# A change to a kernel

A Trainium2 kernel in raw Bass. Each change is traced through the code before it is run; then its result is given, and at the end why.

## The inputs

The reference program's inputs, by name, type and shape:

~~~text
x: float32 [64, 64, 512]
cond_1024: float32 [64, 256]
L0_cond_W3: float32 [256, 512]
L0_cond_b3: float32 [512]
L0_cond_W2: float32 [512, 512]
L0_cond_b2: float32 [512]
L0_ffn_W_base: float32 [512, 512]
L0_ffn_b_base: float32 [512]
L0_ffn_A_s: float32 [512, 16]
L0_ffn_B_s: float32 [16, 512]
L0_ffn_A_r: float32 [6, 512, 16]
L0_ffn_B_r: float32 [6, 16, 512]
L0_ffn_W_router: float32 [512, 6]
L0_ffn_b_router: float32 [6]
~~~

## The kernel

This version passes the check below. Parts that the changes do not touch are left out, as marked.

~~~python
import concourse.bass as bass
from concourse import mybir
from contextlib import ExitStack
def adaln_ffn(nc, x, cond, W3, b3, W2, b2, W_base, b_base, A_s, B_s, A_r, B_r, W_router, b_router, out):
    F32 = mybir.dt.float32
    F32R = mybir.dt.float32r
    ALU = mybir.AluOpType
    ACT = mybir.ActivationFunctionType
    AX = mybir.AxisListType
    P = 128
    B, N, D = x.shape
    Q = cond.shape[1]
    E, _, R = A_r.shape
    KC = D // P
    QC = Q // P
    TG = 512
    TT = TG // P
    BG = TG // N
    NG = B * N // TG
    S = 32
    NQ = P // S
    ONE = E
    SH = 16
    RO = 32
    WARM_LOAD, WARM_W3, WARM_Q = 8, 1, 2
    PAIRED = 4
    PAIRS = (NG - PAIRED) // 2
    assert ONE < SH and SH + R <= RO and RO + E * R == P and TT == KC and NG % 2 == 0 and NG > PAIRED
    x_groups = x.rearrange("b n d -> (b n) d").rearrange("(g t p) d -> g p t d", t=TT, p=P)
    x_quarters = x.rearrange("b n d -> (b n) d").rearrange("(g b i) (q f) -> g q i b f", b=TG // S, i=S, q=NQ)
    out_groups = out.rearrange("b n d -> (b n) d").rearrange("(g t p) d -> g p t d", t=TT, p=P)
    ctx = ExitStack()
    with ctx:
        def sb(name, shape, dt=F32):
            return ctx.enter_context(nc.sbuf_tensor(name, shape, dt))
        def bank(name):
            return ctx.enter_context(nc.psum_tensor(name, [P, 512], F32))
        def sem(name):
            return ctx.enter_context(nc.semaphore(name))
# ... lines 40 to 42 left out
        xs = [sb(f"xs{i}", [P, KC, TG]) for i in range(2)]
        x_hi = sb("x_hi", [P, 8, TG], F32R)
# ... lines 45 to 51 left out
        W2_hi = sb("W2_hi", [P, KC, D], F32R)
        W2_lo = sb("W2_lo", [P, KC, D], F32R)
# ... lines 54 to 60 left out
        with ExitStack() as beginning:
            def early(name, shape, dt=F32):
                return beginning.enter_context(nc.sbuf_tensor(name, shape, dt))
# ... lines 64 to 82 left out
        condT = sb("condT", [P, KC + QC * B])
        qT = sb("qT", [P, KC, B])
# ... lines 85 to 87 left out
        earlier = sb("earlier", [P, E, E])
# ... lines 89 to 95 left out
        w_nat = sb("w_nat", [P, TT, S])
        wT_first = sb("wT", [P, P])[:, :]
        wT_second = Wu_f[:, 0:P]
        UP_TILES = (2, 0, 1, 3)
        m2_ps = [bank(f"m2_ps{t}") for t in range(TT)]
        m1_ps = [bank(f"m1_ps{m}") for m in range(KC - 1)] + [m2_ps[2]]
        hT = bank("hT")
        x_third = xs[0][:, KC - 1, :]
        HEAD_ORDER = (0, 1, 3, 2)
        q_ps = m1_ps
        head_ps = [m2_ps[0], m2_ps[1], m2_ps[3], hT]
        m1_pair, hT_of, m2_of, up_order = [], [hT] * PAIRED, [m2_ps] * PAIRED, [UP_TILES] * PAIRED
        front, back = [m1_ps[0], m1_ps[1], m1_ps[2], hT], [m2_ps[t] for t in UP_TILES]
        for p in range(PAIRS):
            m1_pair.append((front, back))
            hT_of += [front[0], back[0]]
            m2_of += [[front[1], front[2], front[3], back[1]], [back[2], back[3], front[0], front[1]]]
            up_order += [range(TT)] * 2
            front, back = [front[2], front[3], back[1], back[0]], [back[2], back[3], front[0], front[1]]
# ... lines 115 to 120 left out
        W2_loaded = [sem(f"W2_loaded{c}") for c in range(KC)]
        Wb_loaded, Wd_loaded, Wu_loaded = sem("Wb_loaded"), sem("Wd_loaded"), sem("Wu_loaded")
        bias_loaded = sem("bias_loaded")
        idle_ready = sem("idle_ready")
        zeroed, ident_ready, const_ready = sem("zeroed"), sem("ident_ready"), sem("const_ready")
        bias_ready = sem("bias_ready")
        condT_done, condT_copied, q_done, qT_ready = sem("condT_done"), sem("condT_copied"), sem("q_done"), sem("qT_ready")
        W2_hi_ready, Wb_hi_ready, Wd_hi_ready, Wu_hi_ready = sem("W2_hi_ready"), sem("Wb_hi_ready"), sem("Wd_hi_ready"), sem("Wu_hi_ready")
        W2_lo_ready, Wb_lo_ready, Wd_lo_ready, Wu_lo_ready = sem("W2_lo_ready"), sem("Wb_lo_ready"), sem("Wd_lo_ready"), sem("Wu_lo_ready")
        vsum_head_ready, x_third_ready = sem("vsum_head_ready"), sem("x_third_ready")
        xT_ready, vsum_ready, x1_sum_ready, x1_full_ready = sem("xT_ready"), sem("vsum_ready"), sem("x1_sum_ready"), sem("x1_full_ready")
        x1_hi_ready, x1_lo_ready = sem("x1_hi_ready"), sem("x1_lo_ready")
        m1_done, y_full_ready, y_hi_ready, y_lo_ready = sem("m1_done"), sem("y_full_ready"), sem("y_hi_ready"), sem("y_lo_ready")
        h_done = sem("h_done")
        h_head_ready, logit_ready, expo_ready, gate_step = sem("h_head_ready"), sem("logit_ready"), sem("expo_ready"), sem("gate_step")
        w_ready, wT_ready = sem("w_ready"), sem("wT_ready")
        gates_spread = sem("gates_spread")
        x1_lo_pool_ready, V_step, V_hi_ready, V_lo_ready = sem("x1_lo_pool_ready"), sem("V_step"), sem("V_hi_ready"), sem("V_lo_ready")
        pair_turned, pair_vsum_ready, pair_sum_ready, pool_full_ready = sem("pair_turned"), sem("pair_vsum_ready"), sem("pair_sum_ready"), sem("pool_full_ready")
# ... lines 140 to 144 left out
        GATE_STEPS = 10
        block = ctx.enter_context(nc.Block())
        def per_batch(ap):
            return ap.rearrange("p (b n) -> p b n", n=N)
        def nth(g, par, unit):
            return (g + par) * (unit // 2)
        def cond_cols(k):
            return slice(k * (B + KC), k * (B + KC) + B)
        def turned(g, c):
            return KC * (g - 1) + c + 1
        CHUNKS = ((0, 0), (1, 0), (1, 2), (0, 2), (0, 1), (0, 3), (1, 1), (1, 3))
        BY_SCALAR = (((0, 0), (1, 2), (0, 1)), ((0, 0), (0, 1), (1, 1)))
        OPERANDS = ((("x11", 0), ("T1", 0), ("x22", 0), ("T2", 0), ("T3", 0), ("x21", 0), ("T4", 0),
# ... lines 158 to 160 left out
        COMBOS = (("T1", 0), ("T2", 0), ("T3", 0), ("T4", 0), ("T1", 1), ("T2", 1), ("T3", 1), ("T4", 1))
        SLOTS = {("x11", 0): 8, ("T1", 0): 9, ("T2", 0): 10, ("x22", 0): 11, ("T3", 0): 12, ("x21", 0): 13, ("T4", 0): 0,
                 ("x11", 1): 1, ("x21", 1): 2, ("T1", 1): 3, ("T2", 1): 4, ("T3", 1): 5, ("x22", 1): 6, ("T4", 1): 7}
        PRODUCTS = {1: ("W", 0, 0, "x11", 0), 2: ("W", 2, 0, "x21", 1), 3: ("V", 2, 0, "x22", 2), 4: ("W", 2, 256, "T4", 3),
                    5: ("V", 2, 256, "T1", 3), 6: ("V", 0, 0, "T2", 2), 7: ("V", 0, 256, "T3", 0)}
        PRODUCT_ORDER = {(0, 0): (1, 2, 6, 7, 3, 5, 4), (1, 0): (1, 2, 5, 6, 7, 3, 4),
                         (0, 1): (1, 2, 6, 5, 7, 4, 3), (1, 1): (1, 2, 6, 5, 7, 4, 3)}
        assert PAIRS == 2
        USED_BY = {operand: n for n, (_, _, _, operand, _) in PRODUCTS.items()}
        ADD_ORDER = (("C11", "u2", "u4", "u3", "C22", "C12", "C21"), ("C11", "u2", "u4", "u3", "C22", "C21", "C12"))
        C_BANK = {"C11": 1, "C22": 0, "C12": 2, "C21": 3}
        Y_ORDER = ((0, 0), (1, 2), (1, 0), (0, 2), (0, 1), (1, 3), (0, 3), (1, 1))
        def nth_operand(p, name, kk):
            return len(OPERANDS[0]) * p + OPERANDS[p].index((name, kk)) + 1
        BY_VECTOR = (("x22", 1), ("T2", 1))
        def nth_by_vector(p, name, kk):
            return len(BY_VECTOR) * p + BY_VECTOR.index((name, kk)) + 1
        def wait_rest(eng, p, name, kk):
            if (name, kk) in BY_VECTOR:
                eng.wait_ge(vector_lo_ready, nth_by_vector(p, name, kk))
            else:
                by_pool = [operand for operand in OPERANDS[p] if operand not in BY_VECTOR]
                eng.wait_ge(pair_lo_ready, len(by_pool) * p + by_pool.index((name, kk)) + 1)
        def nth_combo(p, name, kk):
            return len(COMBOS) * p + COMBOS.index((name, kk)) + 1
        def nth_chunk(p, half, c):
            return len(CHUNKS) * p + CHUNKS.index((half, c)) + 1
        def by_scalar(p, i):
            return CHUNKS[i] in BY_SCALAR[p]
        def nth_by_scalar(p, half, c):
            return len(BY_SCALAR[0]) * p + BY_SCALAR[p].index((half, c)) + 1
        def nth_by_pool(p, half, c):
            n = CHUNKS.index((half, c)) + 1
            return (len(CHUNKS) - len(BY_SCALAR[0])) * p + sum(not by_scalar(p, i) for i in range(n))
        def wait_full(eng, p, half, c):
            if (half, c) in BY_SCALAR[p]:
                eng.wait_ge(act_full_ready, BG * nth_by_scalar(p, half, c))
            else:
                eng.wait_ge(pool_full_ready, nth_by_pool(p, half, c))
        def offset_by_pool(p, i):
            return p > 0 and i > 3
        def wait_offset(eng, p, half, c):
            n = nth_by_scalar(p, half, c)
            by_pool = sum(offset_by_pool(r, CHUNKS.index(chunk)) for r in range(PAIRS) for chunk in BY_SCALAR[r]
                          if nth_by_scalar(r, *chunk) <= n)
            if offset_by_pool(p, CHUNKS.index((half, c))):
                eng.wait_ge(pool_offset_ready, by_pool)
            else:
                eng.wait_ge(offset_ready, n - by_pool)
        def make_offset(eng, p, half, c, ready):
            g = PAIRED + 2 * p + half
            eng.tensor_tensor(offset[:, nth_by_scalar(p, half, c) - 1, :], sums_of(p, CHUNKS.index((half, c))),
                              qT[:, c, BG * g:BG * (g + 1)], ALU.mult).then_inc(ready, 1)
        def sums_of(p, i):
            cols = slice(400 + BG * i, 400 + BG * (i + 1))
            if p == 0:
                return m1_ps[1 if i in (4, 5) else 2][:, cols]
            if i in (1, 2, 3):
                return m1_pair[0][1][3][:, cols]
            return vsum_pair[i % 4][:, :]
        def wait_sums_read(eng, p, *places):
            for i in places:
                half, c = CHUNKS[i]
                if by_scalar(p, i):
                    wait_offset(eng, p, half, c)
                else:
                    eng.wait_ge(pair_sum_ready, nth_by_pool(p, half, c))
        def nth_product(p, mh, n):
            return 14 * p + 7 * mh + PRODUCT_ORDER[p, mh].index(n) + 1
        def nth_add(p, mh, name):
            return 14 * p + 7 * mh + ADD_ORDER[mh].index(name) + 1
        def nth_y(g, m):
            if g < PAIRED:
                return KC * g + m + 1
            p, half = divmod(g - PAIRED, 2)
            return KC * PAIRED + 8 * p + Y_ORDER.index((half, m)) + 1
        def hi_of(name, kk):
            slot = SLOTS[name, kk]
            return x_hi[:, slot, :] if slot < 8 else x_hi_more[:, slot - 8, :]
        def lo_of(name, kk):
            slot = SLOTS[name, kk]
            return x_lo[:, slot, :] if slot < 8 else x_lo_more[:, slot - 8, :]
        def tile_of(name, kk):
            return {"x11": xs[0][:, kk, :], "T1": xs[0][:, kk, :], "T2": xs[0][:, kk, :],
                    "x12": xs[1][:, kk, :], "T3": xs[1][:, kk, :], "x22": xs[1][:, 2 + kk, :],
                    "x21": xs[0][:, 2 + kk, :], "T4": xs[0][:, 2 + kk, :]}[name]
        def gate_space(g):
            if g < PAIRED:
                ps = m1_ps[2]
            else:
                ps = m1_pair[(g - PAIRED) // 2][1][3]
            h_nat = ps[:, 0:TT * S].rearrange("p (t j) -> p t j", j=S)
            small = [ps[:, TT * S + i * TT * E:TT * S + (i + 1) * TT * E].rearrange("p (t e) -> p t e", e=E) for i in range(3)]
            diff = ps[:, 256:256 + TT * E * E].rearrange("p (t e j) -> p t e j", e=E, j=E)
            return h_nat, small[0], diff, small[1], small[2]
        def wT_of(g):
            return wT_second if g > PAIRED and g % 2 == 1 else wT_first
        def spread_of(g):
            return last_spread if g == NG - 1 else gates_spread
        def gates_of(g):
            return gates_last if g == NG - 1 else gatesT[:, :]
        def load_A_r(eng, chunks):
            for k in chunks:
                eng.dma_start(Wd_f[:, k, RO:P].rearrange("p (e r) -> p e r", r=R),
                              A_r[:, k * P:(k + 1) * P, :].rearrange("e p r -> p e r")).then_inc(Wd_loaded, 16)
        @block.sync
        def _(sp):
            def load_quarters(g):
                for q in range(NQ):
                    sp.dma_start(x_quart[g % 2][q * S:(q + 1) * S, :, :], x_quarters[g][q]).then_inc(quart_loaded[g % 2], 16)
            for t in range(TT):
                sp.dma_start(x_nat[0][:, t, :], x_groups[0][:, t, :]).then_inc(head_loaded[t], 16)
            for k in range(QC):
                sp.dma_start(W3_sb[:, k, :], W3[k * P:(k + 1) * P, :]).then_inc(W3_loaded[k], 16)
            for c in range(KC):
                sp.dma_start(W2_f[:, c, :], W2.rearrange("(p c) n -> p c n", c=KC)[:, c, :]).then_inc(W2_loaded[c], 16)
            sp.dma_start(Wb_f[:, :, :], W_base.rearrange("(k p) d -> p k d", p=P)).then_inc(Wb_loaded, 16)
            sp.wait_ge(zeroed, 3)
            sp.dma_start(Wd_f[:, :, 0:E], W_router.rearrange("(k p) e -> p k e", p=P)).then_inc(Wd_loaded, 16)
            sp.dma_start(Wd_f[:, :, SH:SH + R], A_s.rearrange("(k p) r -> p k r", p=P)).then_inc(Wd_loaded, 16)
            load_A_r(sp, range(KC // 2, KC))
            load_quarters(1)
            sp.wait_ge(zeroed, 4)
            sp.dma_start(Wu_f[ONE:ONE + 1, :], b_base.rearrange("(a d) -> a d", a=1)).then_inc(Wu_loaded, 16)
            sp.dma_start(Wu_f[SH:SH + R, :], B_s).then_inc(Wu_loaded, 16)
            sp.dma_start(Wu_f[RO:P, :], B_r.rearrange("e r d -> (e r) d")).then_inc(Wu_loaded, 16)
            def store(g):
                order = list(up_order[g])
                for t in range(TT):
                    sp.wait_ge(out_ready, TT * g + 1 + max(order.index(i) for i in range(t + 1)))
                    sp.dma_start(out_groups[g][:, t, :], x_nat[g % 2][:, t, :]).then_inc(stored[g % 2], 16)
            def load_x(g):
                if g > 1:
                    sp.wait_ge(stored[g % 2], 16 * TT * (g // 2))
                sp.dma_start(x_nat[g % 2][:, :, :], x_groups[g]).then_inc(x_loaded[g % 2], 16)
            def spread_gates(g):
                sp.wait_ge(wT_ready, g + 1)
                if g == NG - 1:
                    sp.wait_ge(gates_last_ready, 1)
                elif g > 0:
                    sp.wait_ge(hw_ready, g)
                for q in range(NQ):
                    spread = wT_of(g)[q * S:q * S + E, :].unsqueeze(1).to_broadcast([E, R, P])
                    sp.dma_start(gates_of(g)[RO:P, q * P:(q + 1) * P], spread).then_inc(spread_of(g), 16)
# ... lines 305 to 340 left out
        def _(pool):
            nc.gpsimd.memset(ident[:, :], 0.0).then_inc(zeroed, 1)
            nc.gpsimd.memset(earlier[:, :, :], 1.0).then_inc(zeroed, 1)
            nc.gpsimd.memset(Wd_f[:, :, :], 0.0).then_inc(zeroed, 1)
            nc.gpsimd.memset(Wu_f[:, :], 0.0).then_inc(zeroed, 1)
            pool.wait_ge(zeroed, 2)
            nc.gpsimd.affine_select(out=ident[:, :], in_=ident[:, :], compare_op=ALU.not_equal, fill=1.0,
                                    base=0, pattern=[[-1, P]], channel_multiplier=1).then_inc(ident_ready, 1)
# ... lines 349 to 352 left out
            def scaled(tile, g, c):
                return nc.gpsimd.tensor_tensor(per_batch(tile), per_batch(tile),
                                               qT[:, c, BG * g:BG * (g + 1)].unsqueeze(2).to_broadcast([P, BG, N]), ALU.mult)
            def scale(g, c):
                pool.wait_ge(x1_sum_ready, KC * g + c + 1)
                scaled(xs[g % 2][:, c, :], g, c).then_inc(x1_full_ready, 1)
            def x1_rest_third(c):
                slot = KC + c
                pool.wait_ge(x1_hi_ready, KC * 3 + c + 1)
                nc.gpsimd.tensor_tensor(x_lo[:, slot, :], xs[1][:, c, :], x_hi[:, slot, :].bitcast(F32),
                                        ALU.subtract).then_inc(x1_lo_pool_ready, 1)
            def W_rest(lo, full, hi, ready):
                nc.gpsimd.tensor_tensor(lo, full, hi.bitcast(F32), ALU.subtract).then_inc(ready, 1)
            for n, c in enumerate(HEAD_ORDER):
                if n == 2:
                    pool.wait_ge(qT_ready, KC)
                    pool.wait_ge(x1_sum_ready, 3)
                    scaled(x_third, 0, KC - 1).then_inc(x_third_ready, 1)
                pool.wait_ge(W2_hi_ready, n + 1)
                W_rest(W2_lo[:, c, :], W2_f[:, c, :], W2_hi[:, c, :], W2_lo_ready)
            pool.wait_ge(Wd_hi_ready, 1)
            W_rest(Wd_lo[:, :, :], Wd_f[:, :, :], Wd_hi[:, :, :], Wd_lo_ready)
            for k in range(KC):
                pool.wait_ge(Wb_hi_ready, k + 1)
                W_rest(Wb_lo[:, k, :], Wb_f[:, k, :], Wb_hi[:, k, :], Wb_lo_ready)
            scale(1, 0)
            scale(1, 1)
            pool.wait_ge(Wu_hi_ready, 1)
            W_rest(Wu_lo[:, :], Wu_f[:, :], Wu_hi[:, :], Wu_lo_ready)
            for c in range(2, KC):
# ... lines 383 to 385 left out
            def V_rest(c):
                pool.wait_ge(V_hi_ready, c + 1)
                nc.gpsimd.tensor_tensor(V_lo[:, c, :], W2_f[:, c, :], V_hi[:, c, :].bitcast(F32),
                                        ALU.subtract).then_inc(V_lo_ready, 1)
            scale(2, 0)
            pool.wait_ge(W2_lo_ready, KC)
            nc.gpsimd.tensor_tensor(V1, W21, W22, ALU.add).then_inc(V_step, 1)
            scale(2, 1)
            nc.gpsimd.tensor_tensor(V3, W11, W21, ALU.subtract).then_inc(V_step, 1)
            pool.wait_ge(V_step, 2)
            nc.gpsimd.tensor_tensor(V2, V1, W11, ALU.subtract).then_inc(V_step, 1)
            pool.wait_ge(V_step, 3)
            nc.gpsimd.tensor_tensor(V4, W12, V2, ALU.subtract).then_inc(V_step, 1)
            scale(2, 2)
# ... lines 400 to 412 left out
            def prepare(p):
                def scale_pair(half, c):
                    pool.wait_ge(pair_sum_ready, nth_by_pool(p, half, c))
                    scaled(xs[half][:, c, :], PAIRED + 2 * p + half, c).then_inc(pool_full_ready, 1)
                def pool_offset(half, c):
                    pool.wait_ge(pair_vsum_ready, nth_chunk(p, half, c))
                    make_offset(nc.gpsimd, p, half, c, pool_offset_ready)
                def rest(name, kk):
                    pool.wait_ge(pair_hi_ready, nth_operand(p, name, kk))
                    nc.gpsimd.tensor_tensor(lo_of(name, kk), tile_of(name, kk), hi_of(name, kk).bitcast(F32),
                                            ALU.subtract).then_inc(pair_lo_ready, 1)
                def T1(kk):
                    wait_full(pool, p, 1, kk)
                    nc.gpsimd.tensor_tensor(tile_of("T1", kk), tile_of("x12", kk), tile_of("x11", kk),
                                            ALU.subtract).then_inc(combo_ready, 1)
                def T2(kk):
                    wait_full(pool, p, 1, 2 + kk)
                    pool.wait_ge(combo_ready, nth_combo(p, "T1", kk))
                    nc.gpsimd.tensor_tensor(tile_of("T2", kk), tile_of("x22", kk), tile_of("T1", kk),
                                            ALU.subtract).then_inc(combo_ready, 1)
                def T3(kk):
                    wait_full(pool, p, 1, 2 + kk)
                    nc.gpsimd.tensor_tensor(tile_of("T3", kk), tile_of("x22", kk), tile_of("x12", kk),
                                            ALU.subtract).then_inc(combo_ready, 1)
                def T4(kk):
                    wait_full(pool, p, 0, 2 + kk)
                    pool.wait_ge(combo_ready, nth_combo(p, "T2", kk))
                    nc.gpsimd.tensor_tensor(tile_of("T4", kk), tile_of("x21", kk), tile_of("T2", kk),
                                            ALU.subtract).then_inc(combo_ready, 1)
# ... lines 442 to 479 left out
            for p in range(PAIRS):
                prepare(p)
            pool.wait_ge(pair_turned, 8 * PAIRS)
            nc.gpsimd.memset(gates_last[0:RO, :], 1.0).then_inc(gates_last_ready, 1)
        @block.scalar
        def _(act):
# ... lines 486 to 488 left out
            act.wait_ge(ident_ready, 1)
            nc.scalar.activation(h_bias[:, :], ident[:, ONE:ONE + 1], ACT.Copy).then_inc(bias_ready, 1)
            act.wait_ge(bias_ready, 1)
            act.dma_start(h_bias[0:E, :], b_router.rearrange("(e a) -> e a", a=1)).then_inc(bias_loaded, 16)
            def x1_split(g, c):
                act.wait_ge(x1_full_ready, KC * g + c)
                nc.scalar.activation(x_hi[:, KC * (g % 2) + c, :], xs[g % 2][:, c, :], ACT.Copy).then_inc(x1_hi_ready, 1)
            def relu_bank(g, m, ps):
                nc.scalar.activation(y_hi[:, g % 2, m, :], ps[:, :], ACT.Relu, bias=b2_sb[:, m:m + 1]).then_inc(y_hi_ready, 1)
                nc.scalar.activation(ps[:, :], ps[:, :], ACT.Relu, bias=b2_sb[:, m:m + 1]).then_inc(y_full_ready, 1)
            def relu(g, m):
                act.wait_ge(m1_done, KC * g + m + 1)
                relu_bank(g, m, m1_ps[m])
            act.wait_ge(condT_done, 1)
            nc.scalar.activation(condT[:, :], m1_ps[0][:, 0:KC + QC * B], ACT.Copy).then_inc(condT_copied, 1)
            act.wait_ge(zeroed, 3)
            load_A_r(act, range(KC // 2))
            act.wait_ge(b3_loaded, 16)
            def q_relu(c):
                act.wait_ge(q_done, c + 1)
                nc.scalar.activation(qT[:, c, :], q_ps[c][:, 0:B], ACT.Relu,
                                     bias=b3_sb[:, c:c + 1]).then_inc(qT_ready, 1)
            def W2_split(c):
                act.wait_ge(W2_loaded[c], 16)
                nc.scalar.activation(W2_hi[:, c, :], W2_f[:, c, :], ACT.Copy).then_inc(W2_hi_ready, 1)
            def x1_split_head(c):
                if c == KC - 1:
                    act.wait_ge(x_third_ready, 1)
                else:
                    act.wait_ge(x1_full_ready, c + 1)
                nc.scalar.activation(x_hi[:, c, :], x_third if c == KC - 1 else head_ps[c][:, :],
                                     ACT.Copy).then_inc(x1_hi_ready, 1)
            q_relu(0)
            q_relu(1)
            W2_split(0)
            x1_split_head(0)
            q_relu(2)
            q_relu(3)
            x1_split_head(1)
            W2_split(1)
            W2_split(3)
            W2_split(2)
            x1_split_head(3)
            act.wait_ge(Wd_loaded, 16 * (2 + KC))
            nc.scalar.activation(Wd_hi[:, :, :], Wd_f[:, :, :], ACT.Copy).then_inc(Wd_hi_ready, 1)
            x1_split_head(2)
            act.wait_ge(Wb_loaded, 16)
            for k in range(KC):
                nc.scalar.activation(Wb_hi[:, k, :], Wb_f[:, k, :], ACT.Copy).then_inc(Wb_hi_ready, 1)
            act.wait_ge(bias_loaded, 16)
            def hw_split(g):
                act.wait_ge(hw_ready, g + 1)
                if g > PAIRED:
                    act.wait_ge(m2_done, TT * g)
                nc.scalar.activation(hw_hi[:, :], hT_of[g][:, :], ACT.Copy).then_inc(hw_hi_ready, 1)
            act.wait_ge(const_ready, 3)
            def head(g):
                act.wait_ge(h_done, g + 1)
                if g > 0:
                    act.wait_ge(logit_ready, g)
                for q in range(NQ):
                    nc.scalar.activation(h_head[q * S:(q + 1) * S, :], hT_of[g][0:S, q * P:(q + 1) * P], ACT.Identity,
                                         bias=h_bias[0:S, 0:1]).then_inc(h_head_ready, 1)
            def exponentials(g):
                act.wait_ge(logit_ready, g + 1)
                nc.scalar.activation(expo[:, :, :], logit[:, :, :], ACT.Exp).then_inc(expo_ready, 1)
            def V_round(c):
                nc.scalar.activation(V_hi[:, c, :], W2_f[:, c, :], ACT.Copy).then_inc(V_hi_ready, 1)
            def operand(p, name, kk):
                if name[0] == "T":
                    act.wait_ge(combo_ready, nth_combo(p, name, kk))
                else:
                    wait_full(act, p, {"x11": 0, "x21": 0, "x22": 1}[name], kk + (0 if name == "x11" else 2))
                if p > 0:
                    act.wait_ge(product_done, nth_product(p - 1, 1, USED_BY[name]))
                nc.scalar.activation(hi_of(name, kk), tile_of(name, kk), ACT.Copy).then_inc(pair_hi_ready, 1)
            def make_chunk(p, half, c):
                n = nth_by_scalar(p, half, c)
                wait_offset(act, p, half, c)
                for b in range(BG):
                    toks = slice(b * N, (b + 1) * N)
                    which = BG * (2 * p + half) + b
                    nc.scalar.activation(xs[half][:, c, toks], xs[half][:, c, toks], ACT.Identity,
                                         bias=offset[:, n - 1, b:b + 1],
                                         scale=q64[:, c, which:which + 1]).then_inc(act_full_ready, 1)
            for m in range(KC):
                relu(0, m)
            act.wait_ge(qT_ready, KC)
            nc.scalar.activation(q64[:, :, :], qT[:, :, BG * PAIRED:BG * NG], ACT.Copy, scale=float(N)).then_inc(q64_ready, 1)
            act.wait_ge(Wu_loaded, 48)
            nc.scalar.activation(Wu_hi[:, :], Wu_f[:, :], ACT.Copy).then_inc(Wu_hi_ready, 1)
            x1_split(1, 0)
            head(0)
# ... lines 582 to 628 left out
            def pair(p):
                g, more = PAIRED + 2 * p, p < PAIRS - 1
                def copy_p1(mh):
                    act.wait_ge(product_done, nth_product(p, mh, 1))
                    act.wait_ge(adds_ready, 14 * p + 7 * mh)
                    nc.scalar.activation(p1_u2, m1_pair[p][mh][0][:, :], ACT.Copy).then_inc(p1_copied, 1)
                def relu_pair(half, m):
                    mh, name = m % 2, ("C11", "C12", "C21", "C22")[2 * (m // 2) + half]
                    act.wait_ge(adds_ready, nth_add(p, mh, name))
                    relu_bank(g + half, m, m1_pair[p][mh][C_BANK[name]])
                def operand_next(name, kk):
                    if more:
                        operand(p + 1, name, kk)
# ... lines 642 to 689 left out
        def _(dve):
            nc.vector.memset(idle[:, :], 0.0).then_inc(idle_ready, 1)
            def turn_x(g, c):
                if c == 0:
                    dve.wait_ge(quart_loaded[g % 2], nth(g, g % 2, 16 * NQ))
                nc.vector.transpose(xs[g % 2][:, c, :],
                                    x_quart[g % 2][:, :, :].rearrange("p b (i c) -> p c b i", c=KC)[:, c]).then_inc(xT_ready, 1)
            def sums_of_x(g, c):
                return m1_ps[0][:, BG * c:BG * (c + 1)] if g == 3 and c >= 2 else vsum[c % 2][:, :]
            def sum_x(g, c):
                dve.wait_ge(xT_ready, turned(g, c))
                if g == 3 and c >= 2:
                    dve.wait_ge(y_lo_ready, nth_y(2, 0))
                nc.vector.tensor_reduce(sums_of_x(g, c), per_batch(xs[g % 2][:, c, :]), AX.X,
                                        ALU.add).then_inc(vsum_ready, 1)
            def add_sum(g, c):
                dve.wait_ge(vsum_ready, turned(g, c))
                nc.vector.scalar_tensor_tensor(
                    out=per_batch(xs[g % 2][:, c, :]), in0=per_batch(xs[g % 2][:, c, :]), scalar=float(N),
                    in1=sums_of_x(g, c).unsqueeze(2).to_broadcast([P, BG, N]),
                    op0=ALU.mult, op1=ALU.add).then_inc(x1_sum_ready, 1)
            def x1_rest(g, c):
                slot = KC * (g % 2) + c
                dve.wait_ge(x1_hi_ready, KC * g + c + 1)
                nc.vector.tensor_tensor(x_lo[:, slot, :], xs[g % 2][:, c, :],
                                        x_hi[:, slot, :].bitcast(F32), ALU.subtract).then_inc(x1_lo_ready, 1)
            def y_rest(g, m, ps):
                dve.wait_ge(y_full_ready, nth_y(g, m))
                nc.vector.tensor_tensor(y_lo[:, g % 2, m, :], ps[:, :],
                                        y_hi[:, g % 2, m, :].bitcast(F32), ALU.subtract).then_inc(y_lo_ready, 1)
            def sum_head(c):
                dve.wait_ge(head_turned, c + 1)
                nc.vector.tensor_reduce(vsum_head[:, c, :], per_batch(head_ps[c][:, :]), AX.X,
                                        ALU.add).then_inc(vsum_head_ready, 1)
            def add_head(c):
                dve.wait_ge(vsum_head_ready, HEAD_ORDER.index(c) + 1)
                nc.vector.scalar_tensor_tensor(
                    out=per_batch(x_third if c == KC - 1 else head_ps[c][:, :]), in0=per_batch(head_ps[c][:, :]), scalar=float(N),
                    in1=vsum_head[:, c, :].unsqueeze(2).to_broadcast([P, BG, N]),
                    op0=ALU.mult, op1=ALU.add).then_inc(x1_sum_ready, 1)
            def scale_head(c):
                dve.wait_ge(qT_ready, c + 1)
                dve.wait_ge(x1_sum_ready, HEAD_ORDER.index(c) + 1)
                nc.vector.tensor_tensor(per_batch(head_ps[c][:, :]), per_batch(head_ps[c][:, :]),
                                        qT[:, c, 0:BG].unsqueeze(2).to_broadcast([P, BG, N]),
                                        ALU.mult).then_inc(x1_full_ready, 1)
            def rest_head(c):
                dve.wait_ge(x1_hi_ready, HEAD_ORDER.index(c) + 1)
                nc.vector.tensor_tensor(x_lo[:, c, :], x_third if c == KC - 1 else head_ps[c][:, :],
                                        x_hi[:, c, :].bitcast(F32), ALU.subtract).then_inc(x1_lo_ready, 1)
            sum_head(0)
            add_head(0)
            sum_head(1)
            scale_head(0)
            add_head(1)
            scale_head(1)
            rest_head(0)
            sum_head(3)
            add_head(3)
            rest_head(1)
            sum_head(2)
            add_head(2)
            scale_head(2)
            rest_head(3)
            rest_head(2)
            dve.wait_ge(const_ready, 3)
            def rank_experts(g):
# ... lines 757 to 799 left out
            def weigh(g):
                dve.wait_ge(spread_of(g), 16 * NQ * (1 if g == NG - 1 else g + 1))
                nc.vector.scalar_tensor_tensor(out=hT_of[g][:, :], in0=hT_of[g][:, :], scalar=h_bias[:, 0:1],
                                               in1=gates_of(g), op0=ALU.add, op1=ALU.mult).then_inc(hw_ready, 1)
            def hw_rest(g):
                dve.wait_ge(hw_hi_ready, g + 1)
                nc.vector.tensor_tensor(hw_lo[:, :], hT_of[g][:, :], hw_hi[:, :].bitcast(F32),
                                        ALU.subtract).then_inc(hw_lo_ready, 1)
            def add_x(g, *places):
                for n in places:
                    t = up_order[g][n]
                    if g == 0:
                        dve.wait_ge(head_loaded[t], 16)
                    elif n == 0:
                        dve.wait_ge(x_loaded[g % 2], nth(g, g % 2, 16))
                    dve.wait_ge(m2_done, TT * g + n + 1)
                    nc.vector.tensor_tensor(x_nat[g % 2][:, t, :], m2_of[g][t][:, :], x_nat[g % 2][:, t, :],
                                            ALU.add).then_inc(out_ready, 1)
            def total(g, c):
                sum_x(g, c)
                add_sum(g, c)
            def y_rest_single(g, m):
                y_rest(g, m, m1_ps[m])
            def turn_pair(p, i):
                half, c = CHUNKS[i]
                dve.wait_ge(quart_loaded[half], nth(PAIRED + 2 * p + half, half, 16 * NQ))
                if p > 0:
                    wait_rest(dve, p - 1, "T4", c % 2)
                elif half == 1:
                    dve.wait_ge(x1_lo_pool_ready, c + 1)
                nc.vector.transpose(xs[half][:, c, :],
                                    x_quart[half][:, :, :].rearrange("p b (i c) -> p c b i", c=KC)[:, c]).then_inc(pair_turned, 1)
            def sum_pair(p, i):
                half, c = CHUNKS[i]
                if p == 0:
                    dve.wait_ge(y_lo_ready, nth_y(PAIRED - 2, 2) if i < 4 else nth_y(PAIRED - 1, 1 if i < 6 else 2))
                elif 1 <= i <= 3:
                    dve.wait_ge(y_lo_ready, nth_y(PAIRED, KC - 1))
                dve.wait_ge(pair_turned, 8 * p + i + 1)
                nc.vector.tensor_reduce(sums_of(p, i), per_batch(xs[half][:, c, :]), AX.X,
                                        ALU.add).then_inc(pair_vsum_ready, 1)
            def add_pair(p, i):
                half, c = CHUNKS[i]
                dve.wait_ge(pair_vsum_ready, 8 * p + i + 1)
                if by_scalar(p, i):
                    make_offset(nc.vector, p, half, c, offset_ready)
                else:
                    nc.vector.scalar_tensor_tensor(
                        out=per_batch(xs[half][:, c, :]), in0=per_batch(xs[half][:, c, :]), scalar=float(N),
                        in1=sums_of(p, i).unsqueeze(2).to_broadcast([P, BG, N]),
                        op0=ALU.mult, op1=ALU.add).then_inc(pair_sum_ready, 1)
            def total_pair(p, i):
                sum_pair(p, i)
                add_pair(p, i)
            def rest_pair(p, name, kk):
                dve.wait_ge(pair_hi_ready, nth_operand(p, name, kk))
                nc.vector.tensor_tensor(lo_of(name, kk), tile_of(name, kk), hi_of(name, kk).bitcast(F32),
                                        ALU.subtract).then_inc(vector_lo_ready, 1)
            def whole_pair(p, i):
                turn_pair(p, i)
                total_pair(p, i)
# ... lines 861 to 941 left out
                def add(mh, name, out, n, kept):
                    dve.wait_ge(product_done, nth_product(p, mh, n))
                    nc.vector.tensor_tensor(out, m1_pair[p][mh][PRODUCTS[n][4]][:, :], kept, ALU.add).then_inc(adds_ready, 1)
                def C_of(mh, name):
                    return m1_pair[p][mh][C_BANK[name]][:, :]
                def C11(mh):
                    dve.wait_ge(p1_copied, 2 * p + mh + 1)
                    add(mh, "C11", C_of(mh, "C11"), 2, p1_u2)
                def u_2(mh):
                    add(mh, "u2", p1_u2, 6, p1_u2)
                def u_4(mh):
                    dve.wait_ge(adds_ready, nth_add(p, mh, "u2"))
                    add(mh, "u4", u4, 5, p1_u2)
                def u_3(mh):
                    add(mh, "u3", p1_u2, 7, p1_u2)
                def C22(mh):
                    dve.wait_ge(adds_ready, nth_add(p, mh, "u4"))
                    add(mh, "C22", C_of(mh, "C22"), 7, u4)
                def C12(mh):
                    dve.wait_ge(adds_ready, nth_add(p, mh, "u4"))
                    add(mh, "C12", C_of(mh, "C12"), 3, u4)
                def C21(mh):
                    dve.wait_ge(adds_ready, nth_add(p, mh, "u3"))
                    add(mh, "C21", C_of(mh, "C21"), 4, p1_u2)
                def y_rest_pair(half, m):
                    name = ("C11", "C12", "C21", "C22")[2 * (m // 2) + half]
                    y_rest(g + half, m, m1_pair[p][m % 2][C_BANK[name]])
                def turn_next(i):
                    if more:
                        turn_pair(p + 1, i)
                def sum_next(i):
                    if more:
                        sum_pair(p + 1, i)
                def add_next(i):
                    if more:
                        add_pair(p + 1, i)
                def total_next(i):
                    sum_next(i)
                    add_next(i)
# ... lines 981 to 1053 left out
        def _(pe):
            def keep_warm(n):
                for _ in range(n):
                    nc.tensor.matmul(m2_ps[2][:, :], idle[:, 0:P], idle[:, :], start=True, stop=True)
# ... lines 1058 to 1072 left out
            def product(psum, terms, start, stop):
                for i, (lhsT, rhs) in enumerate(terms):
                    mm = nc.tensor.matmul(psum, lhsT, rhs, start=start and i == 0,
                                          stop=stop and i == len(terms) - 1)
                return mm
            def m1(g, m):
# ... lines 1079 to 1087 left out
                for k in range(KC):
                    slot = KC * (g % 2) + k
                    if m == 0 and g < 3:
                        pe.wait_ge(x1_lo_ready, KC * g + k + 1)
                    elif m == 0:
                        pe.wait_ge(x1_lo_pool_ready, k + 1)
                    mm = product(m1_ps[m][:, :], [(W2_hi[:, k, cols], x_hi[:, slot, :]),
                                                 (W2_hi[:, k, cols], x_lo[:, slot, :]),
                                                 (W2_lo[:, k, cols], x_hi[:, slot, :])], k == 0, k == KC - 1)
                mm.then_inc(m1_done, 1)
            def q(k, c):
                mm = nc.tensor.matmul(q_ps[c][:, 0:B], W3_sb[:, k, :].rearrange("p (f c) -> p c f", c=KC)[:, c],
                                      condT[:, cond_cols(k)], start=(k == 0), stop=(k == QC - 1))
                if k == QC - 1:
                    mm.then_inc(q_done, 1)
            def m1_first():
                def chunk(m, k, W, x1):
                    return nc.tensor.matmul(m1_ps[m][:, :], W[:, k, m * P:(m + 1) * P], x1[:, k, :],
                                            start=k == 0 and W is W2_hi and x1 is x_hi,
                                            stop=k == HEAD_ORDER[-1] and x1 is x_lo)
                pe.wait_ge(x1_hi_ready, 1)
                pe.wait_ge(W2_hi_ready, 1)
                for m in range(KC - 1):
                    pe.wait_ge(qT_ready, m + 1)
                    chunk(m, 0, W2_hi, x_hi)
                pe.wait_ge(W2_lo_ready, 1)
                for m in range(KC - 1):
                    chunk(m, 0, W2_lo, x_hi)
                pe.wait_ge(qT_ready, KC)
                chunk(KC - 1, 0, W2_hi, x_hi)
                chunk(KC - 1, 0, W2_lo, x_hi)
                pe.wait_ge(x1_lo_ready, 1)
                for m in range(KC):
                    chunk(m, 0, W2_hi, x_lo)
                for k in range(1, KC // 2):
                    pe.wait_ge(x1_hi_ready, k + 1)
                    pe.wait_ge(W2_hi_ready, k + 1)
                    for m in range(KC):
                        chunk(m, k, W2_hi, x_hi)
                    pe.wait_ge(W2_lo_ready, k + 1)
                    for m in range(KC):
                        chunk(m, k, W2_lo, x_hi)
                    pe.wait_ge(x1_lo_ready, k + 1)
                    for m in range(KC):
                        chunk(m, k, W2_hi, x_lo)
                for tiles in ((0, 1), (2, 3)):
                    for n, k in enumerate(HEAD_ORDER[KC // 2:], KC // 2):
                        pe.wait_ge(x1_hi_ready, n + 1)
                        pe.wait_ge(W2_lo_ready, n + 1)
                        for m in tiles:
                            chunk(m, k, W2_hi, x_hi)
                            chunk(m, k, W2_lo, x_hi)
                            pe.wait_ge(x1_lo_ready, n + 1)
                            last = chunk(m, k, W2_hi, x_lo)
                            if n == KC - 1:
                                last.then_inc(m1_done, 1)
            def m1_second():
# ... lines 1145 to 1151 left out
                for m in range(KC - 1):
                    cols = slice(m * P, (m + 1) * P)
                    for k in range(KC):
                        if m == 0:
                            pe.wait_ge(x1_lo_ready, KC + k + 1)
                        mm = product(m1_ps[m][:, :], [(W2_hi[:, k, cols], x_lo[:, KC + k, :])], False, k == KC - 1)
                    mm.then_inc(m1_done, 1)
            def h(g, k, begin=0, end=KC - 1):
                if g == 0 and k == begin:
                    pe.wait_ge(Wd_lo_ready, 1)
                pe.wait_ge(y_hi_ready, nth_y(g, k))
                product(hT_of[g][:, :], [(Wd_hi[:, k, :], y_hi[:, g % 2, k, :]),
                                        (Wd_lo[:, k, :], y_hi[:, g % 2, k, :])], k == begin, False)
                pe.wait_ge(y_lo_ready, nth_y(g, k))
                mm = product(hT_of[g][:, :], [(Wd_hi[:, k, :], y_lo[:, g % 2, k, :])], False, k == end)
                if k == end:
                    mm.then_inc(h_done, 1)
            def m2(g, t, *chunks):
                for k in chunks:
                    toks = slice(t * P, (t + 1) * P)
                    if g == 0 and t == 0:
                        pe.wait_ge(Wb_lo_ready, k + 1)
                    product(m2_of[g][t][:, :], [(y_hi[:, g % 2, k, toks], Wb_hi[:, k, :]),
                                               (y_hi[:, g % 2, k, toks], Wb_lo[:, k, :]),
                                               (y_lo[:, g % 2, k, toks], Wb_hi[:, k, :])], k == 0, False)
            def up(g, *places):
                for n in places:
                    t = up_order[g][n]
                    toks = slice(t * P, (t + 1) * P)
                    if n == 0:
                        pe.wait_ge(hw_hi_ready, g + 1)
                    product(m2_of[g][t][:, :], [(hw_hi[:, toks], Wu_hi[:, :]),
                                               (hw_hi[:, toks], Wu_lo[:, :])], False, False)
                    if n == 0:
                        pe.wait_ge(hw_lo_ready, g + 1)
                    product(m2_of[g][t][:, :], [(hw_lo[:, toks], Wu_hi[:, :])], False, True).then_inc(m2_done, 1)
            pe.wait_ge(condT_copied, 1)
            pe.wait_ge(W3_loaded[0], 16)
            q(0, 0)
            q(0, 1)
            pe.wait_ge(W3_loaded[1], 16)
            q(1, 0)
            q(1, 1)
            keep_warm(WARM_Q)
            for c in range(2, KC):
                for k in range(QC):
                    q(k, c)
            def single(g):
                if g == 0:
                    m1_first()
                else:
                    if g == 1:
                        m1_second()
                    for m in () if g == 1 else range(KC - 1):
                        m1(g, m)
                    up(g - 1, 0, 1, 2, 3)
                    m1(g, KC - 1)
                for k in range(KC - 1):
                    h(g, k)
                    if g == 0:
                        m2(g, 0, k)
                if g > 0:
                    pe.wait_ge(out_ready, TT * (g - 1) + 2)
                    m2(g, 0, 0, 1)
                h(g, KC - 1)
                if g > 0:
                    m2(g, 0, 2)
                m2(g, 0, 3)
                if g > 0:
                    pe.wait_ge(out_ready, TT * g)
                for t in range(1, TT):
                    m2(g, t, *range(KC))
                if g == 0:
                    pe.wait_ge(Wu_lo_ready, 1)
            def pair(p):
                g, last = PAIRED + 2 * p, p == PAIRS - 1
                def blocks(mh, n):
# ... lines 1229 to 1232 left out
                    for kk in range(2):
# ... lines 1234 to 1240 left out
                        mm = product(ps, [(W_hi[:, k0 + kk, cols], lo_of(operand, kk))], False, kk == 1)
                    mm.then_inc(product_done, 1)
                if p > 0:
                    pe.wait_ge(out_ready, TT * (g - 2) + 2)
# ... lines 1245 to 1313 left out
_INS = ['x', 'cond_1024', 'L0_cond_W3', 'L0_cond_b3', 'L0_cond_W2', 'L0_cond_b2', 'L0_ffn_W_base', 'L0_ffn_b_base',
        'L0_ffn_A_s', 'L0_ffn_B_s', 'L0_ffn_A_r', 'L0_ffn_B_r', 'L0_ffn_W_router', 'L0_ffn_b_router']
_OUTS = [((64, 64, 512), 'float32')]
def kernel(**inputs):
# ... lines 1318 to 1323 left out
    for name in _INS:
        a = _np.ascontiguousarray(inputs[name])
        arrays[f"in_{name}_dram"] = a
        args.append(nc.dram_tensor(f"in_{name}_dram", a.shape, _mybir.dt.from_np(a.dtype), kind="ExternalInput").ap())
    for i, (shape, dtype) in enumerate(_OUTS):
        dt = _mybir.dt.from_np(_np.dtype(dtype))
        args.append(nc.dram_tensor(f"out_{i}_dram", shape, dt, kind="ExternalOutput").ap())
# ... lines 1331 to 1334 left out
~~~

## The check

Each version is built for the chip and then run in the instruction-level simulator with its race detector on. The run must end, and the outputs must be finite and agree with the reference within bounds. A version can fail by a data race, a semaphore race, a deadlock, NaN or inf, wrong values, a read of memory that it has not written, or a refusal by the build. The simulator fills memory that was never written with NaN and refuses most reads of bytes that still belong to an earlier tile.

## Change 1, to the kernel above

~~~diff
--- before.py
+++ after.py
@@ -22,7 +22,7 @@
     ONE = E
     SH = 16
     RO = 32
-    WARM_LOAD, WARM_W3, WARM_Q = 8, 1, 2
+    WARM_LOAD, WARM_W3, WARM_Q = 8, 1, 1
     PAIRED = 4
     PAIRS = (NG - PAIRED) // 2
     assert ONE < SH and SH + R <= RO and RO + E * R == P and TT == KC and NG % 2 == 0 and NG > PAIRED
@@ -102,7 +102,8 @@
         hT = bank("hT")
         x_third = xs[0][:, KC - 1, :]
         HEAD_ORDER = (0, 1, 3, 2)
-        q_ps = m1_ps
+        q_rows_ps, q_turned_ps = m2_ps[2], m1_ps[2]
+        q_rows = xs[1][0:B, 0, :]
         head_ps = [m2_ps[0], m2_ps[1], m2_ps[3], hT]
         m1_pair, hT_of, m2_of, up_order = [], [hT] * PAIRED, [m2_ps] * PAIRED, [UP_TILES] * PAIRED
         front, back = [m1_ps[0], m1_ps[1], m1_ps[2], hT], [m2_ps[t] for t in UP_TILES]
@@ -127,6 +128,7 @@
         condT_done, condT_copied, q_done, qT_ready = sem("condT_done"), sem("condT_copied"), sem("q_done"), sem("qT_ready")
         W2_hi_ready, Wb_hi_ready, Wd_hi_ready, Wu_hi_ready = sem("W2_hi_ready"), sem("Wb_hi_ready"), sem("Wd_hi_ready"), sem("Wu_hi_ready")
         W2_lo_ready, Wb_lo_ready, Wd_lo_ready, Wu_lo_ready = sem("W2_lo_ready"), sem("Wb_lo_ready"), sem("Wd_lo_ready"), sem("Wu_lo_ready")
+        q_rows_done, q_rows_copied, W2_first_ready = sem("q_rows_done"), sem("q_rows_copied"), sem("W2_first_ready")
         vsum_head_ready, x_third_ready = sem("vsum_head_ready"), sem("x_third_ready")
         xT_ready, vsum_ready, x1_sum_ready, x1_full_ready = sem("xT_ready"), sem("vsum_ready"), sem("x1_sum_ready"), sem("x1_full_ready")
         x1_hi_ready, x1_lo_ready = sem("x1_hi_ready"), sem("x1_lo_ready")
@@ -272,7 +274,7 @@
                 sp.dma_start(x_nat[0][:, t, :], x_groups[0][:, t, :]).then_inc(head_loaded[t], 16)
             for k in range(QC):
                 sp.dma_start(W3_sb[:, k, :], W3[k * P:(k + 1) * P, :]).then_inc(W3_loaded[k], 16)
-            for c in range(KC):
+            for c in HEAD_ORDER:
                 sp.dma_start(W2_f[:, c, :], W2.rearrange("(p c) n -> p c n", c=KC)[:, c, :]).then_inc(W2_loaded[c], 16)
             sp.dma_start(Wb_f[:, :, :], W_base.rearrange("(k p) d -> p k d", p=P)).then_inc(Wb_loaded, 16)
             sp.wait_ge(zeroed, 3)
@@ -364,11 +366,14 @@
             def W_rest(lo, full, hi, ready):
                 nc.gpsimd.tensor_tensor(lo, full, hi.bitcast(F32), ALU.subtract).then_inc(ready, 1)
             for n, c in enumerate(HEAD_ORDER):
-                if n == 2:
+                if n == 3:
                     pool.wait_ge(qT_ready, KC)
                     pool.wait_ge(x1_sum_ready, 3)
                     scaled(x_third, 0, KC - 1).then_inc(x_third_ready, 1)
-                pool.wait_ge(W2_hi_ready, n + 1)
+                if n == 0:
+                    pool.wait_ge(W2_first_ready, 1)
+                else:
+                    pool.wait_ge(W2_hi_ready, n)
                 W_rest(W2_lo[:, c, :], W2_f[:, c, :], W2_hi[:, c, :], W2_lo_ready)
             pool.wait_ge(Wd_hi_ready, 1)
             W_rest(Wd_lo[:, :, :], Wd_f[:, :, :], Wd_hi[:, :, :], Wd_lo_ready)
@@ -505,8 +510,9 @@
             load_A_r(act, range(KC // 2))
             act.wait_ge(b3_loaded, 16)
             def q_relu(c):
-                act.wait_ge(q_done, c + 1)
-                nc.scalar.activation(qT[:, c, :], q_ps[c][:, 0:B], ACT.Relu,
+                act.wait_ge(q_done, 1 if c == 0 else KC)
+                q_ps = m1_ps[0][:, 0:B] if c == 0 else q_turned_ps[:, (c - 1) * B:c * B]
+                nc.scalar.activation(qT[:, c, :], q_ps, ACT.Relu,
                                      bias=b3_sb[:, c:c + 1]).then_inc(qT_ready, 1)
             def W2_split(c):
                 act.wait_ge(W2_loaded[c], 16)
@@ -519,14 +525,15 @@
                 nc.scalar.activation(x_hi[:, c, :], x_third if c == KC - 1 else head_ps[c][:, :],
                                      ACT.Copy).then_inc(x1_hi_ready, 1)
             q_relu(0)
+            x1_split_head(0)
+            act.wait_ge(q_rows_done, 1)
+            nc.scalar.activation(q_rows, q_rows_ps[0:B, :], ACT.Copy).then_inc(q_rows_copied, 1)
+            W2_split(1)
             q_relu(1)
-            W2_split(0)
-            x1_split_head(0)
             q_relu(2)
             q_relu(3)
+            W2_split(3)
             x1_split_head(1)
-            W2_split(1)
-            W2_split(3)
             W2_split(2)
             x1_split_head(3)
             act.wait_ge(Wd_loaded, 16 * (2 + KC))
@@ -741,9 +748,11 @@
             add_head(0)
             sum_head(1)
             scale_head(0)
+            dve.wait_ge(W2_loaded[0], 16)
+            nc.vector.tensor_copy(W2_hi[:, 0, :], W2_f[:, 0, :]).then_inc(W2_first_ready, 1)
             add_head(1)
+            rest_head(0)
             scale_head(1)
-            rest_head(0)
             sum_head(3)
             add_head(3)
             rest_head(1)
@@ -1095,8 +1104,15 @@
                                                  (W2_hi[:, k, cols], x_lo[:, slot, :]),
                                                  (W2_lo[:, k, cols], x_hi[:, slot, :])], k == 0, k == KC - 1)
                 mm.then_inc(m1_done, 1)
+            def q_stream(k):
+                mm = nc.tensor.matmul(q_rows_ps[0:B, :], condT[:, cond_cols(k)], W3_sb[:, k, :], start=k == 0, stop=k == QC - 1)
+                if k == QC - 1:
+                    mm.then_inc(q_rows_done, 1)
+            def q_turn(c):
+                nc.tensor.transpose(q_turned_ps[:, (c - 1) * B:c * B], q_rows.rearrange("b (f c) -> b c f", c=KC)[:, c],
+                                    ident[0:B, 0:B]).then_inc(q_done, 1)
             def q(k, c):
-                mm = nc.tensor.matmul(q_ps[c][:, 0:B], W3_sb[:, k, :].rearrange("p (f c) -> p c f", c=KC)[:, c],
+                mm = nc.tensor.matmul(m1_ps[0][:, 0:B], W3_sb[:, k, :].rearrange("p (f c) -> p c f", c=KC)[:, c],
                                       condT[:, cond_cols(k)], start=(k == 0), stop=(k == QC - 1))
                 if k == QC - 1:
                     mm.then_inc(q_done, 1)
@@ -1106,22 +1122,26 @@
                                             start=k == 0 and W is W2_hi and x1 is x_hi,
                                             stop=k == HEAD_ORDER[-1] and x1 is x_lo)
                 pe.wait_ge(x1_hi_ready, 1)
-                pe.wait_ge(W2_hi_ready, 1)
-                for m in range(KC - 1):
-                    pe.wait_ge(qT_ready, m + 1)
-                    chunk(m, 0, W2_hi, x_hi)
+                pe.wait_ge(W2_first_ready, 1)
+                pe.wait_ge(qT_ready, 1)
+                chunk(0, 0, W2_hi, x_hi)
+                chunk(1, 0, W2_hi, x_hi)
+                pe.wait_ge(q_rows_copied, 1)
+                chunk(KC - 1, 0, W2_hi, x_hi)
+                for c in range(1, KC):
+                    q_turn(c)
                 pe.wait_ge(W2_lo_ready, 1)
-                for m in range(KC - 1):
+                for m in (0, 1, KC - 1):
                     chunk(m, 0, W2_lo, x_hi)
                 pe.wait_ge(qT_ready, KC)
-                chunk(KC - 1, 0, W2_hi, x_hi)
-                chunk(KC - 1, 0, W2_lo, x_hi)
+                chunk(2, 0, W2_hi, x_hi)
+                chunk(2, 0, W2_lo, x_hi)
                 pe.wait_ge(x1_lo_ready, 1)
                 for m in range(KC):
                     chunk(m, 0, W2_hi, x_lo)
                 for k in range(1, KC // 2):
                     pe.wait_ge(x1_hi_ready, k + 1)
-                    pe.wait_ge(W2_hi_ready, k + 1)
+                    pe.wait_ge(W2_hi_ready, k)
                     for m in range(KC):
                         chunk(m, k, W2_hi, x_hi)
                     pe.wait_ge(W2_lo_ready, k + 1)
@@ -1188,14 +1208,11 @@
             pe.wait_ge(condT_copied, 1)
             pe.wait_ge(W3_loaded[0], 16)
             q(0, 0)
-            q(0, 1)
+            keep_warm(WARM_Q)
             pe.wait_ge(W3_loaded[1], 16)
             q(1, 0)
-            q(1, 1)
-            keep_warm(WARM_Q)
-            for c in range(2, KC):
-                for k in range(QC):
-                    q(k, c)
+            for k in range(QC):
+                q_stream(k)
             def single(g):
                 if g == 0:
                     m1_first()
~~~

### Trace

1. The hunks in order.
 - `WARM_Q` becomes 1.
 - `q_ps` gives way to `q_rows_ps = m2_ps[2]`, `q_turned_ps = m1_ps[2]` and `q_rows = xs[1][0:B, 0, :]`.
 - Three semaphores are added: `q_rows_done`, `q_rows_copied`, `W2_first_ready`.
 - The W2 loads run in `HEAD_ORDER` (0, 1, 3, 2).
 - Pool: the `x_third` scaling moves to `n == 3`, and the waits before `W_rest` change.
 - Scalar: `q_relu` gets new waits and sources, `q_rows` is copied, `W2_split(0)` goes, and the order shifts.
 - Vector: it copies `W2_hi[:, 0, :]`, and `rest_head(0)` precedes `scale_head(1)`.
 - Tensor: `q_stream` and `q_turn` are new, and `m1_first` and the opening are reordered.

2. `WARM_Q`, and the opening on the tensor queue. `q(0, 0)` starts a group in `m1_ps[0][:, 0:64]`, `keep_warm(1)` writes `m2_ps[2]`, and `q(1, 0)` adds to `m1_ps[0]`. Could the warm matmul's start flag clear the open group's bits? The Trainium skill says on the PSUM page that a first matmul clears only its own 2 KiB bank, and these are two banks. The sum survives. `q_stream(0)` then starts in `m2_ps[2]` and `q_stream(1)` accumulates. The waits on `W3_loaded[0]` and `[1]` cover QC = 2, which the printed `q(0,0)`, `q(1,0)` sequence already presumes.

3. Shapes of `q_stream`. B is 64 from `_OUTS`. The stationary operand `condT[:, cond_cols(k)]` is [128, 64], columns 0:64 for k = 0 and 68:132 for k = 1, out of 4 + 2·64 = 132. The moving operand is `W3_sb[:, k, :]`, [128, 512], and the output is [64, 512] fp32, exactly one bank. Row b, column n holds the sum over inputs of cond times W3, the same quantity that the old product held at [f, b] for n = 4f + c.

4. The row copy on the scalar engine. `act.wait_ge(q_rows_done, 1)` follows the k = 1 matmul's increment, so the read of `m2_ps[2]` is ordered. The bank is rewritten by `chunk(KC - 1, 0, W2_hi, x_hi)`, since `m1_ps[3]` is `m2_ps[2]`. Is that write held? `pe.wait_ge(q_rows_copied, 1)` stands directly before it. That chunk has start true, so it overwrites all 128 partitions.

5. `q_turn`, c = 1, 2, 3. The input `q_rows.rearrange("b (f c) -> b c f", c=KC)[:, c]` is [64, 128] with element step 4, the identity is `ident[0:64, 0:64]`, and the output is [128, 64] at columns 0:64, 64:128 and 128:192 of `m1_ps[2]`. `q_rows` is written by the scalar copy before `q_rows_copied`. Who makes `ident` ready for the tensor engine? The scalar engine waits `ident_ready` before copying `condT`, and the tensor engine waits `condT_copied`, so it is finished. Each transpose may clear bits of `m1_ps[2]`, but no accumulation is open there: `chunk(2, 0, W2_hi, x_hi)`, with start true, comes later.

6. `q_relu` counts. `q(1, 0)` brings `q_done` to 1, and the three transposes bring it to 4. `q_relu(0)` waits 1 and reads `m1_ps[0]`; c = 1, 2, 3 wait 4 and read columns `(c - 1) * B:c * B`, which match. Can the scalar read of `m1_ps[2]` overlap a tensor write to that bank? All transposes have completed at count 4, and the next write is behind `pe.wait_ge(qT_ready, KC)`. `m1_ps[0]` is rewritten only behind `qT_ready` 1. `m1_ps[1]` has no q data any more, so `chunk(1, 0)` needs no such wait.

7. Scratch in `xs[1]`. The vector engine later writes `xs[1][:, 0, :]` by `turn_x(1, 0)`. Could it land while `q_turn` still reads? `turn_x` for group 1 is called after the printed head sequence, which contains `scale_head(1)` waiting `qT_ready` 2. That increment comes from a scalar instruction issued after its wait for `q_done` 4, hence after every transpose. The scratch is free by then. The code that fills `xs[1]` is partly left out, but it lies behind that sequence on the same engine.

8. The first W2 chunk. Vector waits `W2_loaded[0]` 16, copies `W2_f[:, 0, :]` into the F32R `W2_hi[:, 0, :]`, and raises `W2_first_ready`. Pool's n = 0 waits that and subtracts; the tensor engine waits it before `chunk(0, 0, ...)`. Is an F32R output from vector acceptable? `x_lo`, an operand of the same matmuls, is already written by vector `tensor_tensor`, and the low part is taken from the stored bits through `bitcast(F32)`. Later pool work on `W2_f` is behind the pool's own wait on `W2_first_ready`, so the scalar engine's lost wait on `W2_loaded[0]` exposes no printed read.

9. `W2_hi_ready` now ends at 3. Scalar order is chunks 1, 3, 2. Pool at n = 1, 2, 3 handles chunks 1, 3, 2 and waits 1, 2, 3: aligned. The tensor engine at k = 1 waits 1; at chunks 3 and 2 it waits `W2_lo_ready` 3 and 4, which imply the high parts. A wait for 4 in the left-out lines of `m1_second` or elsewhere would never be met; none is printed.

10. `x_third`. Pool at n = 3 waits `qT_ready` 4 and `x1_sum_ready` 3; `add_head(3)` is the third sum, so the data is right. Scalar's `W2_split(2)` precedes `x1_split_head(3)`, which needs `x_third_ready`; pool does not need `W2_split(2)` before scaling. No cycle arises there.

11. Deadlock walk. Scalar: `q_relu(0)` gives `qT_ready` 1. Vector: `scale_head(0)` gives `x1_full_ready` 1, then the W2 copy. Scalar: `x1_split_head(0)`, the row copy, `W2_split(1)`, then waits for `q_done` 4. Tensor: it needs `x1_hi_ready` 1, `W2_first_ready` 1, `qT_ready` 1 and `q_rows_copied` 1, all available, and turns. Scalar then reaches `qT_ready` 4. Vector's `rest_head(0)` needs only `x1_hi_ready` 1, and `scale_head(1)` then gets `qT_ready` 2. `x1_split_head(1)` gets `x1_full_ready` 2. Everything advances.

12. Order of the low parts. Vector still issues `rest_head` as 0, 1, 3, 2, so `x1_lo_ready` keeps its meaning; `x1_full_ready` still counts 0, 1, then 2. In `m1_first`, the m = 2 high product comes before its two other k = 0 terms, so each bank gets one start and the same twelve products.

13. Weighing: blocks, gates, kernel, m1_second, pair, prepare and rank_experts are partly left out. No printed line yields a fault. The riskiest new access is the use of `xs[1]` as scratch for `q_rows`, closed by `dve.wait_ge(qT_ready, c + 1)` in `scale_head(1)`; an unseen wait on the fourth `W2_hi_ready` is the remaining doubt. The forecast is a pass.

Verdict before the run: it passes the check (chance of passing: 86 in 100).

### Result

The version passed the check. It also gave the right result on a Trainium2 chip.

## Why change 1 passed

A near version failed with a data race:

~~~text
PsumBankConflict: PSUM bank conflict (core 0): Activation READ(m1_ps2) and the earlier PE WRITE(m1_ps2) both use PSUM bank 6, partitions 0-31, and nothing orders them: the earlier instruction is PE instruction #38 and engine Activation is only synchronized with PE instructions through #36.
Prior Instruction I-1570 :  PE Matmult out=[dt.float32@m1_ps2_set+128:[[512, 128], [1, 64]]] in=[dt.float32@ident_set:[[128, 64], [1, 64]], dt.float32@xs1_set+3:[[2048, 64], [4, 128]]] start_tensor_calc=True stop_tensor_calc=True is_transpose=True tile_size=(64, 128) tile_position=(0, 0)  update:S[q_done]++1
[cut]
~~~

From that version to this one:

~~~diff
--- before.py
+++ after.py
@@ -511,5 +511,5 @@
             act.wait_ge(b3_loaded, 16)
             def q_relu(c):
-                act.wait_ge(q_done, c + 1)
+                act.wait_ge(q_done, 1 if c == 0 else KC)
                 q_ps = m1_ps[0][:, 0:B] if c == 0 else q_turned_ps[:, (c - 1) * B:c * B]
                 nc.scalar.activation(qT[:, c, :], q_ps, ACT.Relu,
~~~

The fragile place is the sharing of one PSUM bank by the three transposes. `q_turn(1)`, `q_turn(2)` and `q_turn(3)` write columns 0:64, 64:128 and 128:192 of `m1_ps[2]`, each raising `q_done` by one. `q(1, 0)` has already raised it to 1, so the count ends at 4. `act.wait_ge(q_done, 1 if c == 0 else KC)` makes `q_relu(1)` wait for 4, hence for all three transposes. The next tensor write to that bank, `chunk(2, 0, W2_hi, x_hi)`, stands behind `pe.wait_ge(qT_ready, KC)`.

The near version waited `c + 1`, so `q_relu(1)` needed only 2, the first transpose. The message shows this: Activation was synchronized with PE through #36, while #38 wrote `m1_ps2_set+128` from `xs1_set+3`, which is `q_turn(3)`. #36 is likely `q_turn(1)`, and the reader likely `q_relu(1)`.

The deciding rule is in the message and on the PSUM skill page: two engines on one bank and 32-partition quadrant conflict even at disjoint columns. The old code gave each chunk its own `q_ps[c]` bank, so `c + 1` sufficed there. No chip run of the near version is shown; by that page it raises `PSUM_COLLISION` if the read and the write meet in time.

The trace in hindsight. The forecast was right. Step 6 decided it: it counted `q_done` to 4 and asked whether the scalar read could meet a tensor write in the bank, which is the near version's fault. Step 13 ranked the `xs[1]` scratch as riskiest; its closure through `scale_head(1)` holds, since `qT_ready` 2 comes from `q_relu(1)`, after `q_done` 4.

Step 8's "exposes no printed read" holds, but its reason covers only the pool: `V_round` is a printed scalar read of `W2_f[:, c, :]`. Its callers are left out, but they come after the `relu(0, m)` loop, whose wait on `m1_done` follows the tensor engine's wait on `W2_first_ready`, and so the load of chunk 0.

The pass settles for the simulator the doubts resting on left-out lines: no wait for a fourth `W2_hi_ready` hangs the run, and no unseen reader broke. The chip run gave the right result.

To carry over. When several results that had a PSUM bank each are packed into one bank and quadrant, check that the first read by another engine waits for the last tensor write of those results, not just for the write of its own columns, or that the later writes wait for the read.
